# A change to a kernel

A Trainium2 kernel in raw Bass. Each change is traced through the code before it is run; then its result is given, and at the end why.

## The inputs

From the reference program:

~~~python
kernel_name = 'mk_seq_postln_d1_jaxref_r4_f1e456'
_drawn_inputs = setup_inputs
def setup_inputs(seed: int=0):
    np.random.seed(seed)
    _w = jnp.asarray
    def _L0_attn_setup():
        import jax, jax.numpy as jnp
        import numpy as np
        HIDDEN = 256
        HEADS = 16
        key = jax.random.key(seed)
        ks = jax.random.split(key, 7)
        s = 1.0 / np.sqrt(HIDDEN)
        return {'x': jax.random.normal(ks[0], (4, 1024, HIDDEN), dtype=jnp.float32), 'Wq': jax.random.uniform(ks[1], (HIDDEN, HIDDEN), jnp.float32, -s, s), 'bq': jax.random.uniform(ks[2], (HIDDEN,), jnp.float32, -s, s), 'Wk': jax.random.uniform(ks[3], (HIDDEN, HIDDEN), jnp.float32, -s, s), 'bk': jax.random.uniform(ks[4], (HIDDEN,), jnp.float32, -s, s), 'Wv': jax.random.uniform(ks[5], (HIDDEN, HIDDEN), jnp.float32, -s, s), 'bv': jax.random.uniform(ks[6], (HIDDEN,), jnp.float32, -s, s)}
    _L0_attn_in = _L0_attn_setup()
    def _L0_ffn_setup():
        import jax, jax.numpy as jnp
        import numpy as np
        BLOCK = 16
        _GRID = jnp.array([0.0, 0.5, 1.0, 1.5, 2.0, 3.0, 4.0, 6.0], dtype=jnp.float32)
        _MID = jnp.array([0.25, 0.75, 1.25, 1.75, 2.5, 3.5, 5.0], dtype=jnp.float32)
        def fp4_quant_dequant(x):
            shape = x.shape
            xb = x.reshape(shape[:-1] + (shape[-1] // BLOCK, BLOCK))
            scale = jnp.max(jnp.abs(xb), axis=-1, keepdims=True) / 6.0
            scale = jnp.maximum(scale, jnp.float32(1e-12))
            xn = xb / scale
            idx = jnp.searchsorted(_MID, jnp.abs(xn))
            q = _GRID[idx] * jnp.sign(xn) * scale
            return q.reshape(shape)
        def fp4_linear(x, w):
            xq = fp4_quant_dequant(x)
            wq = fp4_quant_dequant(w)
            return jnp.einsum('bsk,nk->bsn', xq, wq)
        key = jax.random.key(seed)
        k1, k2, k3, k4 = jax.random.split(key, 4)
        H, I = (256, 704)
        x = jax.random.normal(k1, (4, 1024, H), dtype=jnp.float32)
        w_gate = jax.random.normal(k2, (I, H), dtype=jnp.float32) * 0.02
        w_up = jax.random.normal(k3, (I, H), dtype=jnp.float32) * 0.02
        w_down = jax.random.normal(k4, (H, I), dtype=jnp.float32) * 0.02
        return {'x': x, 'w_gate': w_gate, 'w_up': w_up, 'w_down': w_down}
    _L0_ffn_in = _L0_ffn_setup()
    _d = {'L0_attn_x': _L0_attn_in['x'], 'L0_attn_Wq': _L0_attn_in['Wq'], 'L0_attn_bq': _L0_attn_in['bq'], 'L0_attn_Wk': _L0_attn_in['Wk'], 'L0_attn_bk': _L0_attn_in['bk'], 'L0_attn_Wv': _L0_attn_in['Wv'], 'L0_attn_bv': _L0_attn_in['bv'], 'L0_ffn_w_gate': _L0_ffn_in['w_gate'], 'L0_ffn_w_up': _L0_ffn_in['w_up'], 'L0_ffn_w_down': _L0_ffn_in['w_down']}
    _x0 = _d['L0_attn_x']
    _d['L0_attn_x'] = jax.random.normal(jax.random.fold_in(jax.random.key(seed), 1), (8, 512, 256), dtype=_x0.dtype)
    del _x0
    return _d
def setup_inputs(seed=0):
    import zlib
    import numpy as np
    out = dict(_drawn_inputs(seed))
    spreads = {}
    factors = {}
    for name, (base, spread) in spreads.items():
        noise = np.random.default_rng([zlib.crc32(name.encode()), seed]).standard_normal(out[name].shape)
        drawn = base * np.exp(spread * noise) if base else spread * noise
        out[name] = jnp.asarray(drawn.astype(out[name].dtype))
    for name, factor in factors.items():
        out[name] = (out[name] * factor).astype(out[name].dtype)
    return out
~~~

## The kernel

This version passes the check below. Parts that the changes do not touch are left out, as marked.

~~~python
from contextlib import ExitStack
import concourse.bass as bass
from concourse import mybir
P = 128
GROUP = 32
# ... lines 6 to 11 stand in the diff
EPS = 1e-5
TINY = 1e-12
SHORT = 1.0 - 2.0 ** -22
STEP = 2.0 ** 22
FLOOR = 1.5 * STEP
def block_kernel(nc, x, Wq, bq, Wk, bk, Wv, bv, w_gate, w_up, w_down, out):
    B, L, D = x.shape
    I = w_gate.shape[0]
    R = T * P
    PAIRS = B * L // R
    DC = D // P
    IC = -(-I // P)
    IL = I - (IC - 1) * P
    NB = I // BLOCK
    XB = T * D // BLOCK
    NG = P // GROUP
    BANK = 512
    SLICES = [(n, min(n + BANK, 2 * I)) for n in range(0, 2 * I, BANK)]
    assert DC == 2 and T * D == BANK and PAIRS % 2 == 0 and PAIRS >= 6 and 2 * I <= 3 * BANK
    xr = x.rearrange("b l d -> (b l) d")
    outr = out.rearrange("b l d -> (b l) d")
    with ExitStack() as ctx:
        def sb(name, shape, dt=F32):
            return ctx.enter_context(nc.sbuf_tensor(name, shape, dt))
        def ps(name):
            return ctx.enter_context(nc.psum_tensor(name, [P, BANK], F32))
        def sem(name):
            return ctx.enter_context(nc.semaphore(name))
        gu_ps = ctx.enter_context(nc.psum_tensor("gu_ps", [P, 3 * BANK], F32))
        xt_ps = ps("xt_ps")
        yt_ps = ps("yt_ps")
# ... lines 43 to 48 stand in the diff
        minus1 = sb("minus1", [P, T])
        eps = sb("eps", [P, T])
        carrier = sb("carrier", [P, 1])
        wq_sb = sb("wq_sb", [P, DC, D])
        wk_sb = sb("wk_sb", [P, DC, D])
        wv_sb = sb("wv_sb", [P, DC, D])
        bq_sb = sb("bq_sb", [P, DC])
        bk_sb = sb("bk_sb", [P, DC])
# ... lines 57 to 66 stand in the diff
        wabs = [sb(f"wabs{k}", [P, WF]) for k in range(3)]
        wam = [sb(f"wam{k}", [P, WF // BLOCK]) for k in range(3)]
# ... lines 69 to 76 stand in the diff
        yT = sb("yT", [P, DC, R])
        v_sb = sb("v_sb", [P, T, D])
        srow = sb("srow", [P, T])
        sc = sb("sc", [P, T, GROUP])
        nmax = sb("nmax", [P, T])
        prob = sb("prob", [P, T, GROUP])
        esum = sb("esum", [P, T])
# ... lines 84 to 93 left out
        res = [sb(f"res{i}", [P, T, D]) for i in range(2)]
        xam = sb("xam", [P, XB])
        xri = sb("xri", [P, XB])
        xnegs = sb("xnegs", [P, XB])
        xrc = sb("xrc", [P, XB])
        xv = sb("xv", [P, XB, BLOCK])
        xabs = sb("xabs", [P, XB, BLOCK])
# ... lines 101 to 107 stand in the diff
        hri = sb("hri", [P, NB])
        hnegs = sb("hnegs", [P, NB])
        hrc = sb("hrc", [P, NB])
        hv = sb("hv", [P, NB, BLOCK])
# ... lines 112 to 119 stand in the diff
        ve2 = sb("ve2", [P, T])
        rs2 = sb("rs2", [P, T])
        mr2 = sb("mr2", [P, T])
        nm2 = sb("nm2", [P, T])
        o_sb = [sb(f"o_sb{i}", [P, T, D]) for i in range(2)]
        qk_loaded = sem("qk_loaded")
        v_loaded = sem("v_loaded")
        w_loaded = [sem(f"w_loaded{k}") for k in range(3)]
        consts = sem("consts")
        padded = sem("padded")
# ... lines 130 to 136 left out
        wvT_ready = sem("wvT_ready")
        bvb_done = sem("bvb_done")
        bvb_ready = sem("bvb_ready")
        wam_ready = sem("wam_ready")
        wri_ready = sem("wri_ready")
        wrc_ready = sem("wrc_ready")
        wnegs_ready = sem("wnegs_ready")
        wv_ready = sem("wv_ready")
        wabs_ready = sem("wabs_ready")
        wplus_ready = sem("wplus_ready")
# ... lines 147 to 153 stand in the diff
        xT_ready = sem("xT_ready")
        yT_done = sem("yT_done")
# ... lines 156 to 162 stand in the diff
        e_ready = sem("e_ready")
        pbd_ready = sem("pbd_ready")
        pv_done = sem("pv_done")
        rden_ready = sem("rden_ready")
        y1_ready = sem("y1_ready")
        st1_ready = sem("st1_ready")
        mv1_ready = sem("mv1_ready")
# ... lines 170 to 172 left out
        xam_ready = sem("xam_ready")
        xri_ready = sem("xri_ready")
        xnegs_ready = sem("xnegs_ready")
        xrc_ready = sem("xrc_ready")
        xv_ready = sem("xv_ready")
        xabs_ready = sem("xabs_ready")
        xplus_ready = sem("xplus_ready")
# ... lines 180 to 186 stand in the diff
        o_ready = sem("o_ready")
        o_stored = [sem(f"o_stored{i}") for i in range(2)]
        gu_done = sem("gu_done")
        sil_ready = sem("sil_ready")
        h_ready = sem("h_ready")
        ham_ready = sem("ham_ready")
        hri_ready = sem("hri_ready")
        hnegs_ready = sem("hnegs_ready")
        hrc_ready = sem("hrc_ready")
        hv_ready = sem("hv_ready")
        habs_ready = sem("habs_ready")
        hplus_ready = sem("hplus_ready")
# ... lines 199 to 205 stand in the diff
            if not isinstance(value, int) or value > 0:
                eng.wait_ge(s, value)
        def spread(ap, n):
            return ap.unsqueeze(2).to_broadcast([P, n, BLOCK])
        def blocks(ap):
# ... lines 211 to 216 stand in the diff
            with eng.Fori(3, PAIRS - 4, 2) as p:
                body(p, 1)
                body(p + 1, 0)
            for p in range(PAIRS - 3, PAIRS):
                body(p, p % 2)
        def half(a, par):
            return (a - par) // 2 + 1
        block = ctx.enter_context(nc.Block())
        @block.sync
        def _(sp):
            def load(a, par):
                after(sp, xT_done, a - 1)
                after(sp, xb_ready, a - 1)
                src = xr[bass.ts(a, R), :].rearrange("(t p) d -> p t d", p=P)
                sp.dma_start(x_in[par][:, :, :], src).then_inc(x_loaded[par], 16)
            def store(a, par):
                sp.wait_ge(o_ready, a + 1)
                dst = outr[bass.ts(a, R), :].rearrange("(t p) d -> p t d", p=P)
                sp.dma_start(dst, o_sb[par][:, :, :]).then_inc(o_stored[par], 16)
            sp.dma_start(wq_sb[:, :, :], Wq.rearrange("(c p) d -> p c d", p=P)).then_inc(qk_loaded, 16)
            sp.dma_start(wk_sb[:, :, :], Wk.rearrange("(c p) d -> p c d", p=P)).then_inc(qk_loaded, 16)
            F = (IC - 1) * P
            for k, w in enumerate((w_gate, w_up)):
                wide = wn[k][:, 0:IC * D].rearrange("p (c d) -> p c d", d=D)
                sp.dma_start(wide[:, 0:IC - 1, :],
                             w[0:F, :].rearrange("(c p) d -> p c d", p=P)).then_inc(w_loaded[k], 16)
                sp.dma_start(wide[0:IL, IC - 1, :], w[F:I, :]).then_inc(w_loaded[k], 16)
                load(k, k)
            sp.dma_start(wn[2][:, 0:DC * I].rearrange("p (c i) -> p c i", i=I),
# ... lines 246 to 257 left out
        def _(gp):
            nc.gpsimd.memset(ident[:, :], 0.0).then_inc(consts, 1)
# ... lines 260 to 264 left out
            nc.gpsimd.affine_select(out=ident[:, :], in_=ident[:, :], compare_op=ALU.not_equal, fill=1.0,
                                    base=0, pattern=[[-1, P]], channel_multiplier=1).then_inc(consts, 1)
            nc.gpsimd.memset(pbd[:, :, :], 0.0).then_inc(pbd_zero, 1)
            def add_bv(a, par):
                gp.wait_ge(x_loaded[par], 16 * half(a, par))
                after(gp, y1_ready, a - 1)
# ... lines 271 to 281 left out
            def norm1(a):
                after(gp, x1_ready, a)
                norm(a, mv1_ready, ln1_step, mv1, ve1, rs1, mr1, nm1)
            def norm2(a):
                after(gp, o_ready, a)
                norm(a, mv2_ready, ln2_step, mv2, ve2, rs2, mr2, nm2)
            def dequantise(k, n):
                gp.wait_ge(wnegs_ready, k + 1)
                gp.wait_ge(wneg_ready, k + 1)
                w = wn[k][:, 0:n].rearrange("p (b k) -> p b k", k=BLOCK)
                nc.gpsimd.tensor_tensor(w, w, spread(wnegs[k][:, 0:n // BLOCK], n // BLOCK),
                                        ALU.mult).then_inc(wq_ready, 1)
# ... lines 294 to 297 left out
            dequantise(0, IC * D)
            dequantise(1, IC * D)
            dequantise(2, DC * I)
# ... lines 301 to 310 left out
        def _(act):
# ... lines 312 to 316 left out
            def copy(dst, src, scale=1.0):
                return nc.scalar.activation(dst, src, ACT.Copy, scale=scale)
            def xT_out(a):
                act.wait_ge(xT_done, a + 1)
                copy(xT[:, :, :].rearrange("p c r -> p (c r)"), xt_ps[:, :]).then_inc(xT_ready, 1)
            def yT_out(a):
                act.wait_ge(yT_done, a + 1)
                for m in range(DC):
                    last = nc.scalar.activation(yT[:, m, :], yt_ps[:, m * R:(m + 1) * R], ACT.Identity,
# ... lines 326 to 337 stand in the diff
                    last = nc.scalar.activation(prob[:, t, :], sc[:, t, :], ACT.Exp, bias=nmax[:, t:t + 1],
                                                accum_out=esum[:, t:t + 1])
                last.then_inc(e_ready, 1)
            def x1_out(a):
                act.wait_ge(ln1_step, 4 * (a + 1))
                for t in range(T):
                    last = nc.scalar.activation(x1[:, t, :], y1[:, t, :], ACT.Identity,
                                                bias=nm1[:, t:t + 1], scale=rs1[:, t:t + 1])
                last.then_inc(x1_ready, 1)
            def res_out(a, par):
                act.wait_ge(x1_ready, a + 1)
                after(act, y2_ready, 2 * a - 2)
                copy(res[par][:, :, :], x1[:, :, :]).then_inc(res_ready, 1)
            def xnegs_out(a):
                act.wait_ge(xri_ready, a + 1)
                copy(xnegs[:, :], xri[:, :], -SHORT).then_inc(xnegs_ready, 1)
            def xabs_out(a):
                act.wait_ge(xv_ready, a + 1)
# ... lines 356 to 362 stand in the diff
            def hnegs_out(p, t):
                act.wait_ge(hri_ready, 2 * p + t + 1)
                copy(hnegs[:, :], hri[:, :], -SHORT).then_inc(hnegs_ready, 1)
            def habs_out(p, t):
                act.wait_ge(hv_ready, 2 * p + t + 1)
# ... lines 368 to 376 stand in the diff
                for t in range(T):
                    last = nc.scalar.activation(o_sb[par][:, t, :], y2[:, t, :], ACT.Identity,
                                                bias=nm2[:, t:t + 1], scale=rs2[:, t:t + 1])
                last.then_inc(o_ready, 1)
            def wnegs_out(k, n):
                act.wait_ge(wri_ready, k + 1)
                copy(wnegs[k][:, 0:n // BLOCK], wri[k][:, 0:n // BLOCK], -SHORT).then_inc(wnegs_ready, 1)
            def wabs_out(k, n):
                act.wait_ge(wv_ready, k + 1)
                nc.scalar.activation(wabs[k][:, 0:n], wn[k][:, 0:n], ACT.Abs, scale=STEP).then_inc(wabs_ready, 1)
            nc.scalar.preload_act_table(ACT.Exp)
            act.wait_ge(A_done, 1)
            copy(A_sb[:, :, :].rearrange("p c d -> p (c d)"), gu_ps[:, 0:DC * D]).then_inc(A_ready, 1)
# ... lines 390 to 399 stand in the diff
            wabs_out(0, IC * D)
            wnegs_out(1, IC * D)
# ... lines 402 to 441 stand in the diff
                    habs_out(p - 1, 1)
                if exists(p + 1):
                    x1_out(p + 1)
                silu(p, 0)
                if exists(p + 1):
                    xnegs_out(p + 1)
                if exists(p + 2):
# ... lines 449 to 451 left out
                if exists(p + 1):
                    xabs_out(p + 1)
                if exists(p + 2):
                    yT_out(p + 2)
                hnegs_out(p, 0)
                habs_out(p, 0)
# ... lines 458 to 474 stand in the diff
            habs_out(PAIRS - 1, 1)
            hT_out(PAIRS - 1, 1)
            o_out(PAIRS - 1, (PAIRS - 1) % 2)
        @block.vector
        def _(dve):
# ... lines 480 to 485 stand in the diff
                dve.wait_ge(sc_ready, a + 1)
                V.tensor_reduce(nmax[:, :], sc[:, :, :], AX.X, ALU.max, negate=True).then_inc(nmax_ready, 1)
            def softmax_out(a):
                dve.wait_ge(e_ready, a + 1)
                for g in range(NG):
                    q = slice(g * GROUP, (g + 1) * GROUP)
                    last = V.transpose(pbd[q, :, q], prob[q, :, :])
                last.then_inc(pbd_ready, 1)
                V.reciprocal(rden[:, :], esum[:, :]).then_inc(rden_ready, 1)
            def residual1(a, par):
# ... lines 496 to 498 left out
                for t in range(T):
                    last = V.scalar_tensor_tensor(y1[:, t, :], yt_ps[:, t * D:(t + 1) * D], rden[:, t:t + 1],
                                                  xb[par][:, t, :], ALU.mult, ALU.add)
                last.then_inc(y1_ready, 1)
            def stats1(a):
                dve.wait_ge(y1_ready, a + 1)
                for t in range(T):
                    last = V.bn_stats(st1[:, t, :], y1[:, t, :])
                last.then_inc(st1_ready, 1)
            def mean_var1(a):
                dve.wait_ge(st1_ready, a + 1)
                V.memset(carrier[:, :], 0.0)
                for t in range(T):
                    last = V.bn_aggr(mv1[:, t, :], st1[:, t, :])
                last.then_inc(mv1_ready, 1)
            def x_max(a):
                dve.wait_ge(x1_ready, a + 1)
                V.tensor_reduce(xam[:, :], blocks(x1[:, :, :]), AX.X, ALU.max,
                                apply_absolute_value=True).then_inc(xam_ready, 1)
            def x_div(a):
                dve.wait_ge(xam_ready, a + 1)
                V.tensor_scalar(xri[:, :], xam[:, :], 1.0 / (6.0 * SHORT), TINY, ALU.mult,
                                ALU.max).then_inc(xri_ready, 1)
            def x_recip(a):
                dve.wait_ge(xri_ready, a + 1)
                V.reciprocal(xrc[:, :], xri[:, :]).then_inc(xrc_ready, 1)
            def x_unit(a):
                dve.wait_ge(xrc_ready, a + 1)
                V.tensor_tensor(xv[:, :, :], blocks(x1[:, :, :]), spread(xrc[:, :], XB), ALU.mult).then_inc(xv_ready, 1)
            def x_plus(a):
                dve.wait_ge(xabs_ready, a + 1)
                V.scalar_tensor_tensor(xplus[:, :, :], xabs[:, :, :], FLOOR, xv[:, :, :], ALU.max,
                                       ALU.add).then_inc(xplus_ready, 1)
            def x_neg(a):
                dve.wait_ge(xplus_ready, a + 1)
                V.scalar_tensor_tensor(xneg[:, :, :], xabs[:, :, :], FLOOR, xplus[:, :, :], ALU.max,
                                       ALU.subtract).then_inc(xneg_ready, 1)
            def x_dequant(a):
                dve.wait_ge(xneg_ready, a + 1)
                dve.wait_ge(xnegs_ready, a + 1)
# ... lines 539 to 544 stand in the diff
                                ALU.mult).then_inc(h_ready, 1)
            def h_max(p, t):
                dve.wait_ge(h_ready, 2 * p + t + 1)
                V.tensor_reduce(ham[:, :], h[:, :, :], AX.X, ALU.max, apply_absolute_value=True).then_inc(ham_ready, 1)
            def h_div(p, t):
                dve.wait_ge(ham_ready, 2 * p + t + 1)
                V.tensor_scalar(hri[:, :], ham[:, :], 1.0 / (6.0 * SHORT), TINY, ALU.mult,
                                ALU.max).then_inc(hri_ready, 1)
            def h_recip(p, t):
                dve.wait_ge(hri_ready, 2 * p + t + 1)
                V.reciprocal(hrc[:, :], hri[:, :]).then_inc(hrc_ready, 1)
            def h_unit(p, t):
                dve.wait_ge(hrc_ready, 2 * p + t + 1)
                V.tensor_tensor(hv[:, :, :], h[:, :, :], spread(hrc[:, :], NB), ALU.mult).then_inc(hv_ready, 1)
            def h_plus(p, t):
                dve.wait_ge(habs_ready, 2 * p + t + 1)
                V.scalar_tensor_tensor(hplus[:, :, :], habs[:, :, :], FLOOR, hv[:, :, :], ALU.max,
                                       ALU.add).then_inc(hplus_ready, 1)
            def h_neg(p, t):
                dve.wait_ge(hplus_ready, 2 * p + t + 1)
                V.scalar_tensor_tensor(hneg[:, :, :], habs[:, :, :], FLOOR, hplus[:, :, :], ALU.max,
                                       ALU.subtract).then_inc(hneg_ready, 1)
            def h_dequant(p, t):
                n = 2 * p + t + 1
# ... lines 569 to 576 stand in the diff
                if t == 0:
                    after(dve, o_ready, p)
                V.tensor_tensor(y2[:, t, :], dn_ps[:, t * D:(t + 1) * D], res[par][:, t, :],
                                ALU.add).then_inc(y2_ready, 1)
            def stats2(p, t):
                dve.wait_ge(y2_ready, 2 * p + t + 1)
                V.bn_stats(st2[:, t, :], y2[:, t, :]).then_inc(st2_ready, 1)
            def mean_var2(p):
                dve.wait_ge(st2_ready, 2 * (p + 1))
                V.memset(carrier[:, :], 0.0)
                for n in range(T):
                    last = V.bn_aggr(mv2[:, n, :], st2[:, n, :])
                last.then_inc(mv2_ready, 1)
            def weight(k):
                n = IC * D if k < 2 else DC * I
                return n // BLOCK, wn[k][:, 0:n].rearrange("p (b k) -> p b k", k=BLOCK), \
                    wabs[k][:, 0:n].rearrange("p (b k) -> p b k", k=BLOCK)
            def w_scale(k):
                nb, w, _ = weight(k)
                dve.wait_ge(w_loaded[k], 32 if k < 2 else 16)
                V.tensor_reduce(wam[k][:, 0:nb], w, AX.X, ALU.max, apply_absolute_value=True).then_inc(wam_ready, 1)
                dve.wait_ge(wam_ready, k + 1)
                V.tensor_scalar(wri[k][:, 0:nb], wam[k][:, 0:nb], 1.0 / (6.0 * SHORT), TINY, ALU.mult,
                                ALU.max).then_inc(wri_ready, 1)
                dve.wait_ge(wri_ready, k + 1)
                V.reciprocal(wrc[k][:, 0:nb], wri[k][:, 0:nb]).then_inc(wrc_ready, 1)
                dve.wait_ge(wrc_ready, k + 1)
                V.tensor_tensor(w, w, spread(wrc[k][:, 0:nb], nb), ALU.mult).then_inc(wv_ready, 1)
            def w_round(k):
                _, w, m = weight(k)
                dve.wait_ge(wabs_ready, k + 1)
# ... lines 608 to 618 stand in the diff
            dve.wait_ge(pbd_zero, 1)
            add_shift(0)
            score_max(0)
            w_scale(2)
            softmax_out(0)
            w_round(1)
# ... lines 625 to 629 left out
            w_round(2)
            softmax_out(1)
            x_max(0)
            x_div(0)
            x_recip(0)
            x_unit(0)
# ... lines 636 to 641 stand in the diff
                if exists(p + 1):
                    residual1(p + 1, 1 - par)
                if exists(p - 1):
                    h_div(p - 1, 1)
                if exists(p + 1):
                    stats1(p + 1)
# ... lines 648 to 656 left out
                    h_neg(p - 1, 1)
                    h_dequant(p - 1, 1)
                if exists(p + 1):
                    x_max(p + 1)
                    x_div(p + 1)
                h_mul(p, 0)
# ... lines 663 to 668 stand in the diff
                    x_plus(p + 1)
                h_recip(p, 0)
                if exists(p + 1):
                    x_neg(p + 1)
                h_unit(p, 0)
                if exists(p + 1):
# ... lines 675 to 681 left out
                if exists(p - 1):
                    mean_var2(p - 1)
                if exists(p + 2):
                    add_shift(p + 2)
                h_dequant(p, 0)
                if exists(p + 2):
# ... lines 688 to 693 stand in the diff
            h_div(last, 1)
            h_recip(last, 1)
            h_unit(last, 1)
            residual2(last, 0, last % 2)
            stats2(last, 0)
# ... lines 699 to 704 stand in the diff
        @block.tensor
        def _(pe):
            def mm(dst, lhsT, rhs, start, stop):
                return nc.tensor.matmul(dst, lhsT, rhs, start=start, stop=stop)
            def xT_in(a, par):
# ... lines 710 to 717 stand in the diff
                                                   x_in[par][:, t, c * P:(c + 1) * P], ident[:, :])
                last.then_inc(xT_done, 1)
            def yT_in(a):
                pe.wait_ge(xT_ready, a + 1)
                after(pe, y1_ready, a)
                for m in range(DC):
                    for c in range(DC):
                        last = mm(yt_ps[:, m * R:(m + 1) * R], A_sb[:, c, m * P:(m + 1) * P], xT[:, c, :],
                                  c == 0, c == DC - 1)
                last.then_inc(yT_done, 1)
            def scores(a):
                pe.wait_ge(yT_ready, a + 1)
                for t in range(T):
                    for g in range(NG):
                        q = slice(g * GROUP, (g + 1) * GROUP)
                        r = slice(t * P + g * GROUP, t * P + (g + 1) * GROUP)
# ... lines 734 to 749 stand in the diff
                pe.wait_ge(pbd_ready, a + 1)
                pe.wait_ge(v_ready, a + 1)
                for t in range(T):
                    last = mm(yt_ps[:, t * D:(t + 1) * D], pbd[:, t, :], v_sb[:, t, :], True, True)
                last.then_inc(pv_done, 1)
            def xqT_in(a):
# ... lines 756 to 787 stand in the diff
                for c in range(DC):
                    last = mm(gu_ps[:, m * D:(m + 1) * D], wq_sb[:, c, m * P:(m + 1) * P], wk_sb[:, c, :],
                              c == 0, c == DC - 1)
            last.then_inc(A_done, 1)
            for i, (w, b) in enumerate(((wk_sb, bq_sb), (wq_sb, bk_sb))):
                for m in range(DC):
                    at = BANK + i * DC + m
                    for c in range(DC):
                        mm(gu_ps[:, at:at + 1], w[:, c, m * P:(m + 1) * P], b[:, c:c + 1], c == 0, c == DC - 1)
            pe.wait_ge(consts, 6)
            pe.wait_ge(bqk_ready, 1)
            for c in range(DC):
                last = mm(gu_ps[:, BANK + 2 * DC:BANK + 2 * DC + 1], ones[:, :], bqk[:, c:c + 1],
# ... lines 801 to 803 left out
            for c in range(DC):
                for e in range(DC):
                    last = nc.tensor.transpose(ha_ps[:, c * D + e * P:c * D + (e + 1) * P],
                                               wv_sb[:, e, c * P:(c + 1) * P], ident[:, :])
            last.then_inc(wvT_done, 1)
            for t in range(T):
                last = mm(dn_ps[:, t * D:(t + 1) * D], ones[0:1, :], bv_sb[0:1, :], True, True)
            last.then_inc(bvb_done, 1)
# ... lines 812 to 819 stand in the diff
            pv_in(0)
            yT_in(1)
# ... lines 822 to 856 stand in the diff
                    xT_in(p + 2, par)
                if exists(p - 1):
                    hT_in(p - 1, 1)
                if exists(p + 2):
                    yT_in(p + 2)
                if exists(p - 1):
                    down(p - 1, 1)
# ... lines 864 to 872 stand in the diff
                if exists(p + 2):
                    pv_in(p + 2)
                down(p, 0)
            iterations(pe, body)
            hT_in(PAIRS - 1, 1)
            down(PAIRS - 1, 1)
# ... lines 879 to 895 left out
~~~

## The check

Each version is built for the chip and then run in the instruction-level simulator with its race detector on. The run must end, and the outputs must be finite and agree with the reference within bounds. A version can fail by a data race, a semaphore race, a deadlock, NaN or inf, wrong values, a read of memory that it has not written, or a refusal by the build. The simulator fills memory that was never written with NaN and refuses most reads of bytes that still belong to an earlier tile. The race detector takes semaphore waits and drains, with what follows from them, as order. Queue order serves between TensorE's matmuls and transposes, except in the row-tile case below; on another engine it does not order a compute instruction's write after an earlier compute instruction's read, whatever the distance. It also counts as data races, when nothing orders them, two engines on one PSUM bank and 32-partition quadrant, reads included; two matmuls from different row tiles of one tiling mode into one bank and quadrant; and two Pool instructions in which different Q7 cores both read or both write the same 16 partitions, the cores being counted from each operand's start partition. A wait on an engine's compute instruction covers its earlier compute instructions. Most reads of SBUF or PSUM bytes last written under another tensor's name are refused, padding included.

## Change 1, to the kernel above

~~~diff
--- before.py
+++ after.py
@@ -6,6 +6,7 @@
 T = 2
 BLOCK = 16
 F32 = mybir.dt.float32
+F32R = mybir.dt.float32r
 ALU = mybir.AluOpType
 ACT = mybir.ActivationFunctionType
 AX = mybir.AxisListType
@@ -43,6 +44,7 @@
         dn_ps = ps("dn_ps")
         ha_ps = ps("ha_ps")
         hv_ps = ps("hv_ps")
+        V_AT = [(hv_ps, 0), (xt_ps, T * GROUP)]
         ident = sb("ident", [P, P])
         ones = sb("ones", [P, P])
         neghalf = sb("neghalf", [P, T])
@@ -57,10 +59,9 @@
         bv_sb = sb("bv_sb", [1, D])
         A_sb = sb("A_sb", [P, DC, D])
         u_sb = sb("u_sb", [P, DC])
-        w_sb = sb("w_sb", [P, DC])
         c_sb = sb("c_sb", [P, 1])
         bqk = sb("bqk", [P, DC])
-        wvT = sb("wvT", [P, DC, D])
+        wvT = sb("wvT", [P, DC, D + 1])
         bv_bc = sb("bv_bc", [P, T, D])
         WF = max(IC * D, DC * I)
         wn = [sb(f"wn{k}", [P, WF]) for k in range(3)]
@@ -69,8 +70,10 @@
         wri = [sb(f"wri{k}", [P, WF // BLOCK]) for k in range(3)]
         wrc = [sb(f"wrc{k}", [P, WF // BLOCK]) for k in range(3)]
         wnegs = [sb(f"wnegs{k}", [P, WF // BLOCK]) for k in range(3)]
-        wgu = sb("wgu", [P, DC, 2 * I])
-        wdT = sb("wdT", [P, IC, D])
+        wgu_hi = sb("wgu_hi", [P, DC, 2 * I], F32R)
+        wgu_lo = sb("wgu_lo", [P, DC, 2 * I], F32R)
+        wdT_hi = sb("wdT_hi", [P, IC, D], F32R)
+        wdT_lo = sb("wdT_lo", [P, IC, D], F32R)
         x_in = [sb(f"x_in{i}", [P, T, D]) for i in range(2)]
         xb = [sb(f"xb{i}", [P, T, D]) for i in range(2)]
         xT = sb("xT", [P, DC, R])
@@ -101,7 +104,8 @@
         xplus = sb("xplus", [P, XB, BLOCK])
         xneg = sb("xneg", [P, XB, BLOCK])
         xq = sb("xq", [P, T, D])
-        xqT = [sb(f"xqT{i}", [P, DC, R]) for i in range(2)]
+        xqT_hi = [sb(f"xqT_hi{i}", [P, DC, R], F32R) for i in range(2)]
+        xqT_lo = [sb(f"xqT_lo{i}", [P, DC, R], F32R) for i in range(2)]
         sil = sb("sil", [P, I])
         h = sb("h", [P, NB, BLOCK])
         ham = sb("ham", [P, NB])
@@ -112,8 +116,9 @@
         habs = sb("habs", [P, NB, BLOCK])
         hplus = sb("hplus", [P, NB, BLOCK])
         hneg = sb("hneg", [P, NB, BLOCK])
-        hq = [sb(f"hq{i}", [P, I]) for i in range(2)]
-        hT = sb("hT", [P, IC, P])
+        hq = [sb(f"hq{i}", [P, IC * P]) for i in range(2)]
+        hT_hi = sb("hT_hi", [P, IC, P], F32R)
+        hT_lo = sb("hT_lo", [P, IC, P], F32R)
         y2 = sb("y2", [P, T, D])
         st2 = sb("st2", [P, T, 6])
         mv2 = sb("mv2", [P, T, 2])
@@ -147,7 +152,8 @@
         wneg_ready = sem("wneg_ready")
         wq_ready = sem("wq_ready")
         wt_done = sem("wt_done")
-        wt_ready = sem("wt_ready")
+        wt_hi_ready = sem("wt_hi_ready")
+        wt_lo_ready = sem("wt_lo_ready")
         x_loaded = [sem(f"x_loaded{i}") for i in range(2)]
         xb_ready = sem("xb_ready")
         xT_done = sem("xT_done")
@@ -156,7 +162,6 @@
         yT_ready = sem("yT_ready")
         v_done = sem("v_done")
         v_ready = sem("v_ready")
-        s_done = sem("s_done")
         srow_ready = sem("srow_ready")
         sc_ready = sem("sc_ready")
         nmax_ready = sem("nmax_ready")
@@ -180,7 +185,8 @@
         xneg_ready = sem("xneg_ready")
         xq_ready = sem("xq_ready")
         xqT_done = sem("xqT_done")
-        xqT_ready = sem("xqT_ready")
+        xqT_hi_ready = sem("xqT_hi_ready")
+        xqT_lo_ready = sem("xqT_lo_ready")
         st2_ready = sem("st2_ready")
         mv2_ready = sem("mv2_ready")
         ln2_step = sem("ln2_step")
@@ -199,7 +205,8 @@
         hneg_ready = sem("hneg_ready")
         hq_ready = sem("hq_ready")
         hT_done = sem("hT_done")
-        hT_ready = sem("hT_ready")
+        hT_hi_ready = sem("hT_hi_ready")
+        hT_lo_ready = sem("hT_lo_ready")
         d_done = sem("d_done")
         y2_ready = sem("y2_ready")
         def after(eng, s, value):
@@ -211,6 +218,20 @@
             return ap.rearrange("p t (b k) -> p (t b) k", k=BLOCK)
         def exists(p):
             return not isinstance(p, int) or 0 <= p < PAIRS
+        def flat(ap):
+            return ap.rearrange("p a b -> p (a b)")
+        FILLS = [(k, kc, lo, min(lo + BANK, I)) for k in range(2) for kc in range(DC) for lo in range(0, I, BANK)]
+        FILLS += [(2, ic, 0, 2 * D) for ic in range(0, IC, 2)]
+        def weight_parts(n):
+            k, c, lo, hi = FILLS[n]
+            at = n % 3 * BANK
+            if k < 2:
+                to = slice(k * I + lo, k * I + hi)
+                return [(gu_ps[:, at:at + hi - lo], wgu_hi[:, c, to], wgu_lo[:, c, to])]
+            if c + 2 < IC:
+                return [(gu_ps[:, at:at + 2 * D], flat(wdT_hi[:, c:c + 2, :]), flat(wdT_lo[:, c:c + 2, :]))]
+            return [(gu_ps[:, at:at + D], wdT_hi[:, c, :], wdT_lo[:, c, :]),
+                    (gu_ps[0:IL, at + D:at + 2 * D], wdT_hi[0:IL, c + 1, :], wdT_lo[0:IL, c + 1, :])]
         def iterations(eng, body):
             for p in range(3):
                 body(p, p % 2)
@@ -326,12 +347,16 @@
                                                 bias=u_sb[:, m:m + 1])
                 last.then_inc(yT_ready, 1)
             def srow_out(a):
-                act.wait_ge(s_done, a + 1)
-                nc.scalar.activation(srow[:, :], xt_ps[:, T * GROUP:T * GROUP + T], ACT.Identity,
-                                     bias=c_sb[:, 0:1]).then_inc(srow_ready, 1)
+                act.wait_ge(v_done, a + 1)
+                for t, (ps_, at) in enumerate(V_AT):
+                    last = nc.scalar.activation(srow[:, t:t + 1], ps_[:, at + D:at + D + 1], ACT.Identity,
+                                                bias=c_sb[:, 0:1])
+                last.then_inc(srow_ready, 1)
             def v_out(a):
                 act.wait_ge(v_done, a + 1)
-                copy(v_sb[:, :, :].rearrange("p t d -> p (t d)"), hv_ps[:, :]).then_inc(v_ready, 1)
+                for t, (ps_, at) in enumerate(V_AT):
+                    last = copy(v_sb[:, t, :], ps_[:, at:at + D])
+                last.then_inc(v_ready, 1)
             def exps(a):
                 act.wait_ge(nmax_ready, a + 1)
                 for t in range(T):
@@ -356,7 +381,7 @@
                 nc.scalar.activation(xabs[:, :, :], xv[:, :, :], ACT.Abs, scale=STEP).then_inc(xabs_ready, 1)
             def xqT_out(a, par):
                 act.wait_ge(xqT_done, a + 1)
-                copy(xqT[par][:, :, :].rearrange("p c r -> p (c r)"), xt_ps[:, :]).then_inc(xqT_ready, 1)
+                copy(flat(xqT_hi[par][:, :, :]), xt_ps[:, :]).then_inc(xqT_hi_ready, 1)
             def silu(p, t):
                 act.wait_ge(gu_done, 2 * p + t + 1)
                 nc.scalar.activation(sil[:, :], gu_ps[:, 0:I], ACT.Silu).then_inc(sil_ready, 1)
@@ -368,9 +393,8 @@
                 nc.scalar.activation(habs[:, :, :], hv[:, :, :], ACT.Abs, scale=STEP).then_inc(habs_ready, 1)
             def hT_out(p, t):
                 act.wait_ge(hT_done, 2 * p + t + 1)
-                copy(hT[:, 0:4, :].rearrange("p c r -> p (c r)"), ha_ps[:, :])
-                copy(hT[:, 4, :], hv_ps[:, 0:P])
-                copy(hT[0:IL, 5, :], hv_ps[0:IL, P:2 * P]).then_inc(hT_ready, 1)
+                copy(flat(hT_hi[:, 0:4, :]), ha_ps[:, :])
+                copy(flat(hT_hi[:, 4:IC, :]), hv_ps[:, 0:(IC - 4) * P]).then_inc(hT_hi_ready, 1)
             def o_out(a, par):
                 act.wait_ge(ln2_step, 4 * (a + 1))
                 after(act, o_stored[par], 16 * (half(a, par) - 1))
@@ -390,10 +414,10 @@
             wnegs_out(0, IC * D)
             act.wait_ge(vec_done, 1)
             copy(u_sb[:, :], gu_ps[:, BANK:BANK + DC])
-            copy(w_sb[:, :], gu_ps[:, BANK + DC:BANK + 2 * DC])
+            copy(wvT[:, :, D], gu_ps[:, BANK + DC:BANK + 2 * DC])
             copy(c_sb[:, :], gu_ps[:, BANK + 2 * DC:BANK + 2 * DC + 1]).then_inc(vec_ready, 1)
             act.wait_ge(wvT_done, 1)
-            copy(wvT[:, :, :].rearrange("p c d -> p (c d)"), ha_ps[:, :]).then_inc(wvT_ready, 1)
+            copy(wvT[:, :, 0:D], ha_ps[:, :].rearrange("p (c d) -> p c d", d=D)).then_inc(wvT_ready, 1)
             act.wait_ge(bvb_done, 1)
             copy(bv_bc[:, :, :].rearrange("p t d -> p (t d)"), dn_ps[:, :]).then_inc(bvb_ready, 1)
             xT_out(0)
@@ -402,40 +426,29 @@
             yT_out(0)
             wabs_out(1, IC * D)
             srow_out(0)
+            v_out(0)
             exps(0)
-            v_out(0)
             wnegs_out(2, DC * I)
             xT_out(1)
             wabs_out(2, DC * I)
             yT_out(1)
             srow_out(1)
+            v_out(1)
             exps(1)
-            v_out(1)
             x1_out(0)
             res_out(0, 0)
             xnegs_out(0)
             xabs_out(0)
-            n = 0
-            for w in range(2):
-                for kc in range(DC):
-                    for lo in range(0, I, BANK):
-                        hi = min(lo + BANK, I)
-                        n += 1
-                        act.wait_ge(wt_done, n)
-                        copy(wgu[:, kc, w * I + lo:w * I + hi],
-                             gu_ps[:, (n - 1) % 3 * BANK:(n - 1) % 3 * BANK + hi - lo]).then_inc(wt_ready, 1)
-            xqT_out(0, 0)
-            nc.scalar.preload_act_table(ACT.Silu)
-            for ic in range(0, IC, 2):
-                n += 1
-                act.wait_ge(wt_done, n)
-                at = (n - 1) % 3 * BANK
-                if ic + 2 < IC:
-                    copy(wdT[:, ic:ic + 2, :].rearrange("p c d -> p (c d)"),
-                         gu_ps[:, at:at + 2 * D]).then_inc(wt_ready, 1)
-                else:
-                    copy(wdT[:, ic, :], gu_ps[:, at:at + D])
-                    copy(wdT[0:IL, ic + 1, :], gu_ps[0:IL, at + D:at + 2 * D]).then_inc(wt_ready, 1)
+            for n in range(len(FILLS)):
+                if FILLS[n][0] == 2 and FILLS[n - 1][0] == 1:
+                    xqT_out(0, 0)
+                    nc.scalar.preload_act_table(ACT.Silu)
+                act.wait_ge(wt_done, n + 1)
+                if n == len(FILLS) - 1:
+                    act.wait_ge(padded, 6)
+                for src, hi, _ in weight_parts(n):
+                    last = copy(hi, src)
+                last.then_inc(wt_hi_ready, 1)
             def body(p, par):
                 if exists(p - 1):
                     hnegs_out(p - 1, 1)
@@ -458,17 +471,16 @@
                 if exists(p + 2):
                     nc.scalar.preload_act_table(ACT.Exp)
                     srow_out(p + 2)
+                    v_out(p + 2)
                     exps(p + 2)
                     nc.scalar.preload_act_table(ACT.Silu)
                 if exists(p + 1):
                     res_out(p + 1, 1 - par)
-                if exists(p + 2):
-                    v_out(p + 2)
-                if exists(p + 1):
-                    xqT_out(p + 1, 1 - par)
                 if exists(p - 1):
                     o_out(p - 1, 1 - par)
                 silu(p, 1)
+                if exists(p + 1):
+                    xqT_out(p + 1, 1 - par)
                 hT_out(p, 0)
             iterations(act, body)
             hnegs_out(PAIRS - 1, 1)
@@ -480,6 +492,7 @@
             V = nc.vector
             def add_shift(a):
                 dve.wait_ge(srow_ready, a + 1)
+                dve.wait_ge(v_ready, a + 1)
                 V.tensor_tensor(sc[:, :, :], xt_ps[:, 0:T * GROUP].rearrange("p (t k) -> p t k", k=GROUP),
                                 srow[:, :].unsqueeze(2).to_broadcast([P, T, GROUP]), ALU.add).then_inc(sc_ready, 1)
             def score_max(a):
@@ -539,6 +552,10 @@
                 after(dve, xqT_done, a)
                 V.tensor_tensor(blocks(xq[:, :, :]), xneg[:, :, :], spread(xnegs[:, :], XB),
                                 ALU.mult).then_inc(xq_ready, 1)
+            def x_low(a, par):
+                dve.wait_ge(xqT_hi_ready, a + 1)
+                V.tensor_tensor(flat(xqT_lo[par][:, :, :]), xt_ps[:, :], flat(xqT_hi[par][:, :, :]),
+                                ALU.subtract).then_inc(xqT_lo_ready, 1)
             def h_mul(p, t):
                 dve.wait_ge(sil_ready, 2 * p + t + 1)
                 V.tensor_tensor(h[:, :, :].rearrange("p b k -> p (b k)"), gu_ps[:, I:2 * I], sil[:, :],
@@ -569,8 +586,13 @@
                 dve.wait_ge(hneg_ready, n)
                 dve.wait_ge(hnegs_ready, n)
                 after(dve, hT_done, n - 2)
-                V.tensor_tensor(hq[t][:, :].rearrange("p (b k) -> p b k", k=BLOCK), hneg[:, :, :],
+                V.tensor_tensor(hq[t][:, 0:I].rearrange("p (b k) -> p b k", k=BLOCK), hneg[:, :, :],
                                 spread(hnegs[:, :], NB), ALU.mult).then_inc(hq_ready, 1)
+            def h_low(p, t):
+                dve.wait_ge(hT_hi_ready, 2 * p + t + 1)
+                V.tensor_tensor(flat(hT_lo[:, 0:4, :]), ha_ps[:, :], flat(hT_hi[:, 0:4, :]), ALU.subtract)
+                V.tensor_tensor(flat(hT_lo[:, 4:IC, :]), hv_ps[:, 0:(IC - 4) * P], flat(hT_hi[:, 4:IC, :]),
+                                ALU.subtract).then_inc(hT_lo_ready, 1)
             def residual2(p, t, par):
                 dve.wait_ge(d_done, 2 * p + t + 1)
                 dve.wait_ge(res_ready, p + 1)
@@ -608,11 +630,20 @@
                 V.scalar_tensor_tensor(w, m, FLOOR, w, ALU.max, ALU.add).then_inc(wplus_ready, 1)
                 dve.wait_ge(wplus_ready, k + 1)
                 V.scalar_tensor_tensor(w, m, FLOOR, w, ALU.max, ALU.subtract).then_inc(wneg_ready, 1)
+            def w_low(n):
+                dve.wait_ge(wt_hi_ready, n + 1)
+                for src, hi, lo in weight_parts(n):
+                    last = V.tensor_tensor(lo, src, hi, ALU.subtract)
+                last.then_inc(wt_lo_ready, 1)
             for k in range(2):
                 V.memset(wn[k][IL:P, (IC - 1) * D:IC * D], 0.0).then_inc(padded, 1)
+            for k in range(2):
+                V.memset(hq[k][:, I:IC * P], 0.0).then_inc(padded, 1)
+            for w in (wdT_hi, wdT_lo):
+                V.memset(w[:, IC - 1, :].bitcast(F32), 0.0).then_inc(padded, 1)
             dve.wait_ge(qk_loaded, 64)
             V.tensor_tensor(bqk[:, :], bq_sb[:, :], bk_sb[:, :], ALU.mult).then_inc(bqk_ready, 1)
-            dve.wait_ge(padded, 2)
+            dve.wait_ge(padded, 6)
             w_scale(0)
             w_scale(1)
             w_round(0)
@@ -636,6 +667,10 @@
             x_plus(0)
             x_neg(0)
             x_dequant(0)
+            for n in range(len(FILLS)):
+                if FILLS[n][0] == 2 and FILLS[n - 1][0] == 1:
+                    x_low(0, 0)
+                w_low(n)
             def body(p, par):
                 if exists(p - 1):
                     h_max(p - 1, 1)
@@ -663,6 +698,8 @@
                 if exists(p + 1):
                     x_recip(p + 1)
                     x_unit(p + 1)
+                if exists(p - 1):
+                    h_low(p - 1, 1)
                 h_max(p, 0)
                 h_div(p, 0)
                 if exists(p + 1):
@@ -688,6 +725,9 @@
                     score_max(p + 2)
                     softmax_out(p + 2)
                 h_mul(p, 1)
+                if exists(p + 1):
+                    x_low(p + 1, 1 - par)
+                h_low(p, 0)
             iterations(dve, body)
             last = PAIRS - 1
             h_max(last, 1)
@@ -699,6 +739,7 @@
             h_plus(last, 1)
             h_neg(last, 1)
             h_dequant(last, 1)
+            h_low(last, 1)
             residual2(last, 1, last % 2)
             stats2(last, 1)
             mean_var2(last)
@@ -710,8 +751,9 @@
                 pe.wait_ge(x_loaded[par], 16 * half(a, par))
                 if isinstance(a, int) and a == 1:
                     pe.wait_ge(sc_ready, 1)
+                    pe.wait_ge(v_ready, 1)
                 else:
-                    after(pe, xqT_ready, a - 1)
+                    after(pe, xqT_lo_ready, a - 1)
                 for c in range(DC):
                     for t in range(T):
                         last = nc.tensor.transpose(xt_ps[:, c * R + t * P:c * R + (t + 1) * P],
@@ -734,16 +776,11 @@
                         for c in range(DC):
                             mm(xt_ps[q, t * GROUP:(t + 1) * GROUP], yT[:, c, r], xT[:, c, r],
                                c == 0, c == DC - 1)
-                for t in range(T):
-                    for c in range(DC):
-                        last = mm(xt_ps[:, T * GROUP + t:T * GROUP + t + 1], xT[:, c, t * P:(t + 1) * P],
-                                  w_sb[:, c:c + 1], c == 0, c == DC - 1)
-                last.then_inc(s_done, 1)
             def v_in(a):
                 after(pe, v_ready, a)
-                for t in range(T):
+                for t, (ps_, at) in enumerate(V_AT):
                     for c in range(DC):
-                        last = mm(hv_ps[:, t * D:(t + 1) * D], xT[:, c, t * P:(t + 1) * P], wvT[:, c, :],
+                        last = mm(ps_[:, at:at + D + 1], xT[:, c, t * P:(t + 1) * P], wvT[:, c, :],
                                   c == 0, c == DC - 1)
                 last.then_inc(v_done, 1)
             def pv_in(a):
@@ -756,32 +793,36 @@
                 pe.wait_ge(xq_ready, a + 1)
                 if exists(a + 1):
                     pe.wait_ge(sc_ready, a + 2)
+                    pe.wait_ge(v_ready, a + 2)
                 for c in range(DC):
                     for t in range(T):
                         last = nc.tensor.transpose(xt_ps[:, c * R + t * P:c * R + (t + 1) * P],
                                                    xq[:, t, c * P:(c + 1) * P], ident[:, :])
                 last.then_inc(xqT_done, 1)
             def gate_up(p, t, par):
-                pe.wait_ge(xqT_ready, p + 1)
+                pe.wait_ge(xqT_lo_ready, p + 1)
                 after(pe, h_ready, 2 * p + t)
                 for lo, hi in SLICES:
-                    for c in range(DC):
-                        last = mm(gu_ps[:, lo:hi], xqT[par][:, c, t * P:(t + 1) * P], wgu[:, c, lo:hi],
-                                  c == 0, c == DC - 1)
+                    for i, (xs, ws) in enumerate(((xqT_hi[par], wgu_hi), (xqT_hi[par], wgu_lo), (xqT_lo[par], wgu_hi))):
+                        for c in range(DC):
+                            last = mm(gu_ps[:, lo:hi], xs[:, c, t * P:(t + 1) * P], ws[:, c, lo:hi],
+                                      i + c == 0, i + c == 2 + DC - 1)
                 last.then_inc(gu_done, 1)
             def hT_in(p, t):
                 pe.wait_ge(hq_ready, 2 * p + t + 1)
                 for ic in range(IC):
-                    w = P if ic < IC - 1 else IL
-                    dst = ha_ps[0:w, ic * P:(ic + 1) * P] if ic < 4 else hv_ps[0:w, (ic - 4) * P:(ic - 3) * P]
-                    last = nc.tensor.transpose(dst, hq[t][:, ic * P:ic * P + w], ident[:, :])
+                    dst = ha_ps[:, ic * P:(ic + 1) * P] if ic < 4 else hv_ps[:, (ic - 4) * P:(ic - 3) * P]
+                    last = nc.tensor.transpose(dst, hq[t][:, ic * P:(ic + 1) * P], ident[:, :])
                 last.then_inc(hT_done, 1)
             def down(p, t):
-                pe.wait_ge(hT_ready, 2 * p + t + 1)
+                pe.wait_ge(hT_hi_ready, 2 * p + t + 1)
                 after(pe, y2_ready, 2 * p + t)
-                for ic in range(IC):
-                    w = P if ic < IC - 1 else IL
-                    last = mm(dn_ps[:, t * D:(t + 1) * D], hT[0:w, ic, :], wdT[0:w, ic, :], ic == 0, ic == IC - 1)
+                for i, (hs, ws) in enumerate(((hT_hi, wdT_hi), (hT_hi, wdT_lo), (hT_lo, wdT_hi))):
+                    if i == 2:
+                        pe.wait_ge(hT_lo_ready, 2 * p + t + 1)
+                    for ic in range(IC):
+                        last = mm(dn_ps[:, t * D:(t + 1) * D], hs[:, ic, :], ws[:, ic, :],
+                                  i + ic == 0, i + ic == 2 + IC - 1)
                 last.then_inc(d_done, 1)
             pe.wait_ge(qk_loaded, 64)
             for m in range(DC):
@@ -812,8 +853,8 @@
             xT_in(0, 0)
             pe.wait_ge(A_ready, 1)
             yT_in(0)
+            scores(0)
             pe.wait_ge(vec_ready, 1)
-            scores(0)
             pe.wait_ge(wvT_ready, 1)
             v_in(0)
             xT_in(1, 1)
@@ -822,35 +863,28 @@
             scores(1)
             v_in(1)
             pv_in(1)
-            n = 0
-            def bank():
-                after(pe, wt_ready, n - 3)
-                return (n - 1) % 3 * BANK
-            for k in range(2):
-                pe.wait_ge(wq_ready, k + 1)
-                for kc in range(DC):
-                    for lo in range(0, IC, 4):
-                        n += 1
-                        at = bank()
-                        for c in range(lo, min(lo + 4, IC)):
-                            w = P if c < IC - 1 else IL
-                            last = nc.tensor.transpose(gu_ps[:, at + (c - lo) * P:at + (c - lo) * P + w],
-                                                       wn[k][0:w, c * D + kc * P:c * D + (kc + 1) * P],
-                                                       ident[0:w, 0:w])
-                        last.then_inc(wt_done, 1)
-            xqT_in(0)
-            pe.wait_ge(wq_ready, 3)
-            for lo in range(0, IC, 2):
-                n += 1
-                at = bank()
-                for ic in range(lo, lo + 2):
-                    w = P if ic < IC - 1 else IL
-                    for c in range(DC):
-                        o = at + (ic - lo) * D + c * P
-                        last = nc.tensor.transpose(gu_ps[0:w, o:o + P], wn[2][:, c * I + ic * P:c * I + ic * P + w],
-                                                   ident[:, :])
+            for n, (k, c, lo, hi) in enumerate(FILLS):
+                if k != FILLS[n - 1][0]:
+                    if k == 2:
+                        xqT_in(0)
+                    pe.wait_ge(wq_ready, k + 1)
+                after(pe, wt_lo_ready, n - 2)
+                at = n % 3 * BANK
+                if k < 2:
+                    for o in range(lo, hi, P):
+                        w = min(P, hi - o)
+                        last = nc.tensor.transpose(gu_ps[:, at + o - lo:at + o - lo + w],
+                                                   wn[k][0:w, o // P * D + c * P:o // P * D + (c + 1) * P],
+                                                   ident[0:w, 0:w])
+                else:
+                    for ic in range(c, c + 2):
+                        w = P if ic < IC - 1 else IL
+                        for m in range(DC):
+                            o = at + (ic - c) * D + m * P
+                            last = nc.tensor.transpose(gu_ps[0:w, o:o + P],
+                                                       wn[2][:, m * I + ic * P:m * I + ic * P + w], ident[:, :])
                 last.then_inc(wt_done, 1)
-            pe.wait_ge(wt_ready, n)
+            pe.wait_ge(wt_lo_ready, len(FILLS))
             def body(p, par):
                 gate_up(p, 0, par)
                 if exists(p + 2):
@@ -864,9 +898,9 @@
                 if exists(p + 2):
                     scores(p + 2)
                     v_in(p + 2)
+                gate_up(p, 1, par)
                 if exists(p + 1):
                     xqT_in(p + 1)
-                gate_up(p, 1, par)
                 if exists(p + 2):
                     pe.wait_ge(v_ready, p + 3)
                 hT_in(p, 0)
~~~

### Trace

1. Hunks in order.
 - F32R alias; `V_AT = [(hv_ps, 0), (xt_ps, 64)]` splits V over two banks.
 - `w_sb` goes; `wvT` becomes [P,2,257].
 - `wgu`, `wdT`, `xqT`, `hT` become F32R hi/lo pairs; `hq` widens to 768 columns.
 - Semaphores `wt_ready`, `xqT_ready`, `hT_ready` split into hi/lo; `s_done` goes.
 - `flat`, `FILLS`, `weight_parts` are new.
 - ACT: srow and V from `V_AT`, hi copies, one fill loop, `xqT_out` after `silu(p,1)`.
 - DVE: `add_shift` waits `v_ready`; new `x_low`, `h_low`, `w_low`; pad memsets, `padded` 2 to 6.
 - PE: srow folded into `v_in`, three-term products, 128-row tail, `xqT_in` after `gate_up(p,1)`.

2. Space. Growth per partition: wgu 11264, wdT 6144, xqT 4096, hT 3072, hq 512, wvT 16 less w_sb 8: about 25 KB. The large printed buffers come to roughly 170 KB against about 208 KiB usable. PSUM stays at 3+5 = 8 banks. Room remains.

3. V layout. `ps_[:, at:at + D + 1]` covers hv_ps 0:257 and xt_ps 64:321, each inside one 512-column bank. Could the start flag in `v_in` harm the scores in xt_ps 0:64? The Trainium skill's PSUM page says the first matmul clears bits, not data, and every score group has stopped by then. The scores survive.

4. xt_ps sharing. `add_shift` reads xt_ps on DVE while PE or ACT could be in that bank. It waits `v_ready >= a + 1`, behind `v_done`, so both V matmuls and both ACT reads are over. The next writers: `xT_in(1)` waits `sc_ready` 1 and `v_ready` 1; `xqT_in(a)` waits `sc_ready` and `v_ready` a+2; `xT_in(p+2)` waits `xqT_lo_ready` p+1, after `x_low(p)`. For p = PAIRS-2, `xqT_in(PAIRS-1)` skips its pair of waits, but `gate_up(p, ...)` already waited `xqT_lo_ready` PAIRS-1. No bank conflict remains.

5. Removed waits. `s_done` ordered `srow_out`; `v_done` replaces it. The rewrite of `srow` at a=2 needs `add_shift(1)` finished: PE passed `sc_ready` 2 in `xqT_in(0)` before `v_in(2)`. For a=1, `xT_in(1)` waited `sc_ready` 1. `scores(0)` now precedes the `vec_ready` wait, yet uses only yT and xT; `v_in(0)`, which reads `wvT[:, :, D]`, follows `vec_ready` and `wvT_ready`. `c_sb` is read in `srow_out(0)` behind `v_done`, hence behind `vec_ready`. `v_sb` rewritten by `v_out(1)`: PE issues `pv_in(0)` before `v_in(1)`, and MATMULs complete in program order, so `v_done` 2 covers that read.

6. FILLS. I=704: lo 0 and 512, times 2 kc, times 2 weights = 8, plus ic 0, 2, 4 = 11. PE n=0: `FILLS[-1][0]` is 2, differs from 0, so `wq_ready` 1 is waited. n=4 waits 2; n=8 runs `xqT_in(0)` then waits 3. `after(pe, wt_lo_ready, n - 2)`: n=3 waits 1, releasing bank 0 after `w_low(0)`; n=10 waits 8, the low part of fill 7, whose bank 7%3 = 1 = 10%3. The subtraction itself waits `wt_hi_ready`, so ACT has left the bank. n=10 has c=4, `c + 2 < IC` false, so only rows 0:64 of chunk 5 are read, matching the transposes. ACT and DVE both place the xqT step before n=8, in step with PE.

7. Tail rows. `down` now reads 128 rows of chunk 5. Are rows 64:128 defined? `hq[k][:, I:IC * P]` is zeroed, and the transposes deliver zeros. `wdT_hi` and `wdT_lo` are zeroed across chunk 5 under their own names; ACT's write at n=10 follows `act.wait_ge(padded, 6)`, DVE's follows its own wait of 6. Every increment is on DVE: 2+2+2 = 6. No NaN enters. The memset goes through `.bitcast(F32)`; whether a builder check demands F32R producers for such operands, the Trainium skill does not say.

8. Operands. Each low part has one PSUM input and one SBUF input, which VectorE allows. Products pair F32R with F32R into fp32 PSUM, at most 512 columns; M and K are 128. Start is true only at i=0, c=0; stop in `gate_up` at i+c = 3, only (2,1); in `down` at 7, only (2,5). The dropped lo×lo term is of second order, so values should hold close to fp32.

9. ha_ps, hv_ps, hT. `hT_in(p,0)` overwrites banks read by `h_low(p-1,1)`: PE ran `down(p-1,1)`, which waits `hT_lo_ready` 2p. `hT_in(p-1,1)` follows `down(p-1,0)` likewise. `v_in(p+2)` writes hv_ps after `down(p-1,1)`; `hT_in(p,0)` waits `v_ready` p+3. `hT_hi` is rewritten behind `hT_done`, which follows the previous `down`; `hT_lo` follows it transitively. xqT_hi/lo of one parity, last read by `gate_up(p-1,1)`, are rewritten behind `xqT_done` of p+1.

10. Deadlock, middle trip. `h_low(p-1,1)` needs ACT's `hT_out(p-1,1)`, whose call in the body is in unprinted lines; PE's `hT_in(p-1,1)` needs only `h_dequant(p-1,1)`, earlier on DVE. `xabs_out` needs `x_unit(p+1)`, ahead of `h_low`. `add_shift(p+2)` needs `v_out`, whose PE chain needs `hT_lo_ready` 2p, already given. `exps` needs `score_max`; `h_mul(p,1)` needs `silu(p,1)` after them. Then `xqT_in`, `xqT_out`, `x_low`, and `hT_in(p,0)`, `hT_out`, `h_low` occur in the same order on three engines. First trip: p-1 parts are skipped. Last: `h_low(last, 1)` precedes `residual2(last, 1, ...)`. No cycle shows; Pool's prologue prints `dequantise(2)` right after the others, needing only `w_round(2)`.

11. Weighing. The riskiest new access is V and srow sharing xt_ps with the scores; `dve.wait_ge(v_ready, a + 1)` and the `v_ready` waits in `xT_in` and `xqT_in` close it. What stays open is the builder's view of F32R operands zeroed through an F32 view. The forecast is a pass, with refusal by the build the main alternative.

Verdict before the run: it passes the check (chance of passing: 76 in 100).

### Result

The version passed the check.

## Why change 1 passed

A near version failed with a data race:

~~~text
PsumBankConflict: PSUM bank conflict (core 0): DVE READ(xt_ps) and the earlier Activation READ(xt_ps) both use PSUM bank 3, partitions 0-31, and nothing orders them: the earlier instruction is Activation instruction #21 and engine DVE is only synchronized with Activation instructions through #19.
Prior Instruction I-418 : ACT Activation out=[dt.float32@v_sb_set+256:[[512, 128], [1, 256]]] in=[dt.float32@xt_ps_set+64:[[512, 128], [1, 256]], 0, 1, 0] func=ActivationFunctionType.Copy  update:S[v_ready]++1
[cut]
~~~

From that version to this one:

~~~diff
--- before.py
+++ after.py
@@ -493,4 +493,5 @@
             def add_shift(a):
                 dve.wait_ge(srow_ready, a + 1)
+                dve.wait_ge(v_ready, a + 1)
                 V.tensor_tensor(sc[:, :, :], xt_ps[:, 0:T * GROUP].rearrange("p (t k) -> p t k", k=GROUP),
                                 srow[:, :].unsqueeze(2).to_broadcast([P, T, GROUP]), ALU.add).then_inc(sc_ready, 1)
~~~

The easiest place to break is the PSUM bank of `xt_ps`. `V_AT` now puts half of V, and one column of the row shift, beside the scores at columns 64 to 320. ACT therefore reads that bank in `v_out` just when DVE wants the scores in `add_shift`.

`srow_ready` is raised by the last activation of `srow_out`, before the `v_out` copies, so it does not cover them. The line `dve.wait_ge(v_ready, a + 1)` does: `v_ready` is raised by the second copy, the one from `xt_ps`, and a wait on an engine's compute instruction covers its earlier compute instructions.

The near version differs only by lacking that line. Its message names a DVE read of `xt_ps` against Activation instruction #21, the Copy from `xt_ps_set+64` into `v_sb_set+256` that updates `v_ready`. DVE was ordered only through #19, likely the second `srow_out` activation. The message does not print the DVE instruction, but `add_shift` is the likely one.

The check's rule counts two engines on one bank and 32-partition quadrant as a race, reads included. The Trainium skill's PSUM page reports measured collisions of ScalarE and VectorE reads, at disjoint columns too. PE's next transposes into the bank are held by the `sc_ready` waits and the added `v_ready` waits in `xT_in(1)` and `xqT_in`, and elsewhere by `xqT_lo_ready`.

On a chip. No chip run of this version is shown, and a pass in the simulator leaves that open.

The trace in hindsight. The forecast was right, and step 4 decided it by closing `add_shift` with the `v_ready` wait. Step 2 is false at "wvT 16": two extra fp32 columns are 8 bytes per partition, which the removed `w_sb` cancels; the total, 25,088 bytes, is still about 25 KB. Step 10 leaves out a wait at "needing only w_round(2)": `dequantise` also waits `wnegs_ready`, raised by `wnegs_out(2, DC * I)` on ACT. That wait adds no new dependency, because `w_round(2)` waits for `wabs_out(2, DC * I)`, which comes later on ACT. Step 10 also rests on the left-out call of `hT_out(p - 1, 1)`. The result settles step 7's doubt only as far as these memsets go, since the build accepted the F32R tiles zeroed through `bitcast(F32)`, and step 8's guess about the dropped low-by-low product, for these inputs.

To carry over. When a change moves a matmul output into a PSUM bank that already holds another result, check that each engine reading that bank is ordered after the last earlier access of the other engines to the same 32-partition quadrant of it, reads and disjoint columns included, and does not merely wait for its own operand's semaphore.
